# A change to a kernel

A Trainium2 kernel in raw Bass. Each change is traced through the code before it is run; then its result is given, and at the end why.

## The inputs

From the reference program:

~~~python
kernel_name = 'mk_xattn_ffn_d1_seqx_r4_77f853'
~~~

The reference program's inputs, by name, type and shape:

~~~text
x: float32 [8, 256, 256]
ctx_1024: float32 [8, 256, 256]
mask_BxS2_ik1: int32 [8, 256]
L0_ffn_w1_w: float32 [1024, 256]
L0_ffn_w1_s: float32 [1024]
L0_ffn_w2_w: float32 [1024, 256]
L0_ffn_w2_s: float32 [1024]
L0_ffn_h1_w: float32 [1024, 1024]
L0_ffn_h1_s: float32 [1024]
L0_ffn_h2_w: float32 [1024, 1024]
L0_ffn_h2_s: float32 [1024]
L0_ffn_w3_w: float32 [256, 1024]
L0_ffn_w3_s: float32 [256]
~~~

## The kernel

This version passes the check below. Parts that the changes do not touch are left out, as marked.

~~~python
from contextlib import ExitStack
import concourse.bass as bass
from concourse import mybir
F32 = mybir.dt.float32
F32R = mybir.dt.float32r
BF16 = mybir.dt.bfloat16
I32 = mybir.dt.int32
U16 = mybir.dt.uint16
ALU = mybir.AluOpType
ACT = mybir.ActivationFunctionType
RADD = bass.bass_isa.ReduceOp.add
P = 128
BATCH, SEQ, EMB, HID = 8, 256, 256, 1024
PAIR = 2
TOK = PAIR * SEQ
TILES = BATCH // PAIR
ROWS = TOK // P
EC = EMB // P
HC = HID // P
KEYS = P + SEQ
EPS = 1e-5
SCALE = float(EMB) ** -0.5
MASKED = -1.5e38
FLOOR = -1.0e37
PIECE = 1024
GU_P = 2 * EC * HID // PIECE
H_P = HC * HID // PIECE
DOWN_P = HC * EMB // PIECE
PIECES = GU_P + 2 * H_P + DOWN_P
GATE_UP_A, GATE_UP_B, HID1A, HID1B, HID1C, HID2A, HID2B, HID2C, DOWN = range(9)
HID1_CHUNKS = {HID1A: (0, 3), HID1B: (3, 5), HID1C: (5, 8)}
HID2_CHUNKS = {HID2A: (0, 3), HID2B: (3, 5), HID2C: (5, 8)}
SPANS = {GATE_UP_A: (0, GU_P // 2), GATE_UP_B: (GU_P // 2, GU_P), DOWN: (PIECES - DOWN_P, PIECES)}
SPANS.update({seg: (GU_P + a, GU_P + b) for seg, (a, b) in HID1_CHUNKS.items()})
SPANS.update({seg: (GU_P + H_P + a, GU_P + H_P + b) for seg, (a, b) in HID2_CHUNKS.items()})
RING = 6
CH = 3 * HC
def xattn_ffn(nc, x, ctx_rows_d, ctx_cols_d, mask_d, weights_d, scales_d, down_scale_d, out):
    staged_d = nc.dram_tensor("weights_staged", [PIECES, P, PIECE], F32).ap()
    x_v = x.rearrange("(t r p) d -> t p r d", p=P, r=ROWS)
    ctx_v = ctx_rows_d.rearrange("(t r p) d -> t p r d", p=P, r=ROWS)
    out_v = out.rearrange("(t r p) d -> t p r d", p=P, r=ROWS)
    stack = ExitStack()
    with stack:
        def sb(name, shape, dt=F32):
            return stack.enter_context(nc.sbuf_tensor(name, shape, dt))
        def sem(name):
            return stack.enter_context(nc.semaphore(name))
# ... lines 49 to 63 left out
        down_scale = sb("down_scale", [P, EMB])
        scales = sb("scales", [P, 4, HC])
        ident = sb("ident", [P, P])
        tri = sb("tri", [P, P])
        scaled = sb("scaled", [P, 2, EMB])
        low_sums = sb("low_sums", [P, PIECES])
        seg_flags = sb("seg_flags", [P, len(SPANS)])
        stats = sb("stats", [P, ROWS, 6])
        mean_var = sb("mean_var", [P, ROWS, 2])
        var_eps = sb("var_eps", [P, ROWS])
        rstd = sb("rstd", [P, ROWS])
        minus_half = sb("minus_half", [P, ROWS])
        row_max = sb("row_max", [P, ROWS])
# ... lines 77 to 87 left out
        att = [stack.enter_context(nc.psum_tensor(f"att{n}", [P, 512], F32)) for n in range(2)]
        ring = [stack.enter_context(nc.psum_tensor(f"ring{n}", [P, 512], F32)) for n in range(RING)]
# ... lines 90 to 97 left out
        out_stored = sem("out_stored")
        ident_made = sem("ident_made")
        idle_made = sem("idle_made")
        tri_made = sem("tri_made")
        pool_step = sem("pool_step")
        rstd_ready = sem("rstd_ready")
        flag_ready = sem("flag_ready")
        low_summed = sem("low_summed")
        q_evacuated = sem("q_evacuated")
        probs_ready = sem("probs_ready")
        xn_hi_ready = sem("xn_hi_ready")
        residual_set = sem("residual_set")
        gate_done = sem("gate_done")
# ... lines 111 to 115 left out
        maxed = sem("maxed")
# ... lines 117 to 120 left out
        probs_evac = [sem(f"probs_evac{b}") for b in range(PAIR)]
# ... lines 122 to 128 left out
        q_turned = sem("q_turned")
        scores_done = sem("scores_done")
        probs_turned = sem("probs_turned")
        attended = sem("attended")
        xn_turned = sem("xn_turned")
        gate_mm = sem("gate_mm")
        up_mm = sem("up_mm")
        hid_mm = sem("hid_mm")
        down_mm = sem("down_mm")
        def key_cols(q):
            return slice(0, P) if q == 0 else slice(P, KEYS)
        block = stack.enter_context(nc.Block())
        @block.sync
        def _(sp):
            def load_queries(t):
                for b in range(PAIR):
                    rows = slice(2 * b, 2 * b + 2)
                    sp.dma_start(x_in[:, rows], x_v[t][:, rows]).then_inc(x_loaded[b], 16)
            def load_keys(t):
                sp.dma_start(ctx_cols[:], ctx_cols_d[t]).then_inc(ctx_cols_in, 16)
            def load_mask(t):
                sp.dma_start(mask[:].bitcast(I32), mask_d[t].partition_broadcast(P)).then_inc(mask_loaded, 16)
            def load_values(t):
                sp.dma_start(ctx_rows[:], ctx_v[t]).then_inc(ctx_rows_in, 16)
            def load_next(t):
                sp.wait_ge(x_attn_done, ROWS * t)
                load_queries(t)
                load_keys(t)
                load_mask(t)
                load_values(t)
            def stage(n):
                sp.dma_start(staged_d[n], weights_d[n]).then_inc(staged[n], 16)
            def load_piece(n):
                sp.wait_ge(staged[n], 16)
                sp.dma_start(weights[:, n].bitcast(F32), staged_d[n]).then_inc(loaded[n], 16)
            def store(t):
                for r in range(ROWS):
                    sp.wait_ge(result_done, ROWS * t + r + 1)
                    sp.dma_start(out_v[t][:, r], residual[:, r]).then_inc(out_stored, 16)
            load_queries(0)
            load_keys(0)
            load_mask(0)
            stage(0)
            stage(1)
            load_values(0)
            load_piece(0)
            sp.dma_start(scales[:], scales_d).then_inc(scales_in, 16)
            load_piece(1)
            ahead = 2
            for n in range(2, 2 + ahead):
                stage(n)
            for n in range(2, PIECES):
                load_piece(n)
                if n + ahead < PIECES:
                    stage(n + ahead)
                if n == SPANS[HID1A][0]:
                    sp.dma_start(down_scale[:], down_scale_d.partition_broadcast(P)).then_inc(down_scale_in, 16)
                if n == SPANS[HID1B][0]:
                    sp.wait_ge(x_attn_done, ROWS)
                    load_queries(1)
                if n == SPANS[HID1C][1] - 1:
                    load_keys(1)
                    load_mask(1)
                    load_values(1)
            for t in range(TILES - 2):
                load_next(t + 2)
                store(t)
            for t in range(TILES - 2, TILES):
                store(t)
            sp.wait_ge(out_stored, 16 * ROWS * TILES)
        @block.gpsimd
        def _(pool):
            steps = [0]
            def chain(ins):
                ins.then_inc(pool_step, 1)
                steps[0] += 1
                pool.wait_ge(pool_step, steps[0])
            chain(nc.gpsimd.memset(ident[:], 0.0))
            nc.gpsimd.affine_select(out=ident[:], in_=ident[:], compare_op=ALU.not_equal, fill=1.0, base=0,
                                    pattern=[[-1, P]], channel_multiplier=1).then_inc(ident_made, 1)
            nc.gpsimd.memset(minus_half[:], -0.5).then_inc(ident_made, 1)
            chain(nc.gpsimd.memset(tri[:], 0.0))
            nc.gpsimd.affine_select(out=tri[:], in_=tri[:], compare_op=ALU.is_ge, fill=MASKED, base=0,
                                    pattern=[[-1, P]], channel_multiplier=1).then_inc(tri_made, 1)
            pool.wait_ge(ident_made, 2)
            def make_rstd(t, norm, rows=range(ROWS)):
                pool.wait_ge(moments, ROWS * (2 * t + norm) + rows[-1] + 1)
                cols = slice(rows[0], rows[-1] + 1)
                chain(nc.gpsimd.tensor_scalar(var_eps[:, cols], mean_var[:, cols, 1], 1.0, EPS, ALU.mult, ALU.add))
                nc.gpsimd.tensor_tensor(rstd[:, cols], var_eps[:, cols], minus_half[:, cols], op=ALU.pow
                                        ).then_inc(rstd_ready, len(rows))
            def combine_flag(seg):
                first, end = SPANS[seg]
                pool.wait_ge(low_summed, end)
                while end - first > 1:
                    h = (end - first) // 2
                    chain(nc.gpsimd.tensor_tensor(low_sums[:, first:first + h], low_sums[:, first:first + h],
                                                  low_sums[:, end - h:end], op=ALU.add))
                    end -= h
                nc.gpsimd.partition_all_reduce(seg_flags[:, seg:seg + 1], low_sums[:, first:first + 1], P, RADD
                                               ).then_inc(flag_ready, 1)
            make_rstd(0, 0, range(0, 2))
            make_rstd(0, 0, range(2, ROWS))
            make_rstd(0, 1, range(0, 2))
            combine_flag(GATE_UP_A)
            make_rstd(0, 1, range(2, ROWS))
            combine_flag(GATE_UP_B)
            combine_flag(HID1A)
            combine_flag(HID1B)
            make_rstd(1, 0)
            for seg in (HID1C, HID2A, HID2B, HID2C):
                combine_flag(seg)
            make_rstd(1, 1)
            combine_flag(DOWN)
            for t in range(2, TILES):
                make_rstd(t, 0)
                make_rstd(t, 1)
        @block.scalar
        def _(act):
            def test_piece(n):
                act.wait_ge(loaded[n], 16)
                if n:
                    act.wait_ge(low_summed, n)
                low = weights[:, n].bitcast(U16)[:, 0:2 * PIECE:2]
                nc.scalar.activation(test_out, low, ACT.Copy, accum_out=low_sums[:, n:n + 1]
                                     ).then_inc(low_summed, 1)
            def evacuate_q(t):
                for b in range(PAIR):
                    act.wait_ge(q_turned, PAIR * t + b + 1)
                    nc.scalar.activation(turned[:, b * 512:(b + 1) * 512], att[b][:], ACT.Copy, scale=SCALE
                                         ).then_inc(q_evacuated, 1)
            def exponentials(t):
                for n in range(ROWS):
                    b, cols = n // 2, key_cols(n % 2)
                    if n % 2 == 0:
                        act.wait_ge(neg_ready, PAIR * t + b + 1)
                    nc.scalar.activation(probs[:, b, cols], probs[:, b, cols], ACT.Exp, bias=neg_max[:, n:n + 1],
                                         accum_out=row_sum[:, n:n + 1]).then_inc(probs_ready, 1)
            def split_xn(t):
                for b in range(PAIR):
                    act.wait_ge(xn_turned, PAIR * t + b + 1)
                    nc.scalar.activation(xn_hi[:, :, b * SEQ:(b + 1) * SEQ],
                                         att[b][:].rearrange("p (c t) -> p c t", c=EC), ACT.Copy
                                         ).then_inc(xn_hi_ready, 1)
            def set_residual(t):
                act.wait_ge(x_attn_done, ROWS * (t + 1))
                if not isinstance(t, int) or t > 0:
                    act.wait_ge(out_stored, 16 * ROWS * t)
                nc.scalar.activation(residual[:], x_attn[:], ACT.Copy).then_inc(residual_set, 1)
            def hi_part(t, c):
                act.wait_ge(gated, HC * t + c + 1)
                nc.scalar.activation(h_hi[0][:, c], act32[:, c % 3], ACT.Copy).then_inc(hi_done, 1)
            def first_layer(t, tests=()):
                for c in range(HC + 1):
                    if c < HC:
                        act.wait_ge(gate_mm, HC * t + c + 1)
                        if c >= 2 or not isinstance(t, int) or t > 0:
                            act.wait_ge(gated, HC * t + c - 1)
                        nc.scalar.activation(gate[:, c % 2], ring[2 * c % RING][:], ACT.Silu,
                                             scale=gate_scale[:, c:c + 1]).then_inc(gate_done, 1)
                    if c >= 1:
                        hi_part(t, c - 1)
                    if c in (0, 2, 4) and tests:
                        test_piece(tests.pop(0))
            def gelu(t, layer, c):
                n = HC * (layer + 1) + c
                scale = (h1_scale, h2_scale)[layer]
                act.wait_ge(hid_mm, 2 * HC * t + HC * layer + c + 1)
                act.wait_ge(split, CH * t + n - 2)
                nc.scalar.activation(act32[:, n % 3], ring[(2 * HC + HC * layer + c) % RING][:], ACT.Gelu,
                                     scale=scale[:, c:c + 1]).then_inc(gelu_done, 1)
            def tile(t, tests=None, more=True):
                tests = tests or {}
                first_layer(t, tests.get("first layer", []))
                for layer in range(2):
                    for c in range(HC):
                        gelu(t, layer, c)
                        if (layer, c) == (0, 1):
                            set_residual(t)
                        for n in tests.get((layer, c), []):
                            test_piece(n)
                        if more and (layer, c) == (0, HID1_CHUNKS[HID1B][1] - 1):
                            evacuate_q(t + 1)
                        if more and (layer, c) == (0, HC - 1):
                            exponentials(t + 1)
                if more:
                    split_xn(t + 1)
                    load_table(1, ACT.Silu)
            def load_table(n, function):
                nc.scalar.activation(table_out[:, n:n + 1], zero_col[:], function)
            act.wait_ge(down_free, ROWS)
            load_table(0, ACT.Exp)
            evacuate_q(0)
            exponentials(0)
            act.wait_ge(probs_turned, PAIR)
            nc.scalar.activation(probs_t[:, 1], att[1][:, 0:KEYS], ACT.Copy).then_inc(probs_evac[1], 1)
            load_table(1, ACT.Silu)
            for n in range(*SPANS[GATE_UP_A]):
                test_piece(n)
            split_xn(0)
            for n in range(*SPANS[GATE_UP_B]):
                test_piece(n)
            act.wait_ge(scales_in, 16)
            tests = {"first layer": list(range(*SPANS[HID1A]))}
            after = ((0, 0), (0, 0), (0, 1), (0, 1), (0, 2), (0, 4), (0, 5), (0, 6),
                     (1, 0), (1, 1), (1, 2), (1, 3), (1, 3), (1, 5), (1, 6))
            for n, at in zip(range(SPANS[HID1B][0], PIECES), after, strict=True):
                tests.setdefault(at, []).append(n)
            tile(0, tests)
            for t in range(1, TILES - 1):
                tile(t)
            tile(TILES - 1, more=False)
        @block.vector
        def _(dve):
            def norm_stats(r, src):
                nc.vector.bn_stats(out=stats[:, r], in_=src[:, r]).then_inc(stats_step, 1)
            def wait_stats(t, norm, r):
                dve.wait_ge(stats_step, ROWS * (2 * t + norm) + r + 1)
            def norm_moments(r):
                nc.vector.bn_aggr(out=mean_var[:, r], in_=stats[:, r]).then_inc(moments, 1)
            def normalise(t, norm, src, r):
                if r % 2 == 0:
                    dve.wait_ge(moments, ROWS * (2 * t + norm) + r + 2)
                    dve.wait_ge(rstd_ready, ROWS * (2 * t + norm) + (r + 2 if isinstance(t, int) and t == 0 else ROWS))
                nc.vector.tensor_scalar(xn[:, r], src[:, r], mean_var[:, r, 0:1], rstd[:, r:r + 1],
                                        ALU.subtract, ALU.mult).then_inc(xn_ready, 1)
            def make_mask(t):
                dve.wait_ge(mask_loaded, 16 * (t + 1))
                nc.vector.tensor_scalar(mask[:], mask[:].bitcast(I32), 0.0, MASKED, ALU.is_equal, ALU.mult
                                        ).then_inc(mask_step, 1)
                dve.wait_ge(mask_step, t + 1)
                for b in range(PAIR):
                    for at in (0, KEYS - P):
                        ins = nc.vector.tensor_tensor(mask[:, b, at:at + P], mask[:, b, at:at + P], tri[:],
                                                      op=ALU.add)
                ins.then_inc(mask_made, 1)
            def wait_scores(t):
                dve.wait_ge(mask_made, t + 1)
                dve.wait_ge(scores_done, PAIR * (t + 1))
            def mask_and_max(t, b):
                for n in (2 * b, 2 * b + 1):
                    cols = key_cols(n % 2)
                    nc.vector.tensor_tensor_reduce(out=probs[:, b, cols], in0=att[b][:, cols], in1=mask[:, b, cols],
                                                   scale=1.0, scalar=FLOOR, op0=ALU.add, op1=ALU.max,
                                                   accum_out=row_max[:, n:n + 1]).then_inc(maxed, 1)
                dve.wait_ge(maxed, ROWS * t + 2 * b + 2)
                nc.vector.tensor_scalar(neg_max[:, 2 * b:2 * b + 2], row_max[:, 2 * b:2 * b + 2], -1.0, None, ALU.mult
                                        ).then_inc(neg_ready, 1)
            def evacuate_probs(t, b):
                dve.wait_ge(probs_turned, PAIR * t + b + 1)
                nc.vector.tensor_copy(probs_t[:, b], att[b][:, 0:KEYS]).then_inc(probs_evac[b], 1)
            def add_attention(t, b):
                if b == 0:
                    dve.wait_ge(probs_ready, ROWS * (t + 1))
                    nc.vector.reciprocal(inv_sum[:], row_sum[:]).then_inc(inv_ready, 1)
                    dve.wait_ge(inv_ready, t + 1)
                if b == 0 and (not isinstance(t, int) or t > 0):
                    dve.wait_ge(residual_set, t)
                dve.wait_ge(attended, PAIR * t + b + 1)
                for r in (2 * b, 2 * b + 1):
                    nc.vector.scalar_tensor_tensor(out=x_attn[:, r], in0=att[b][:, (r % 2) * EMB:][:, 0:EMB],
                                                   scalar=inv_sum[:, r:r + 1], in1=x_in[:, r],
                                                   op0=ALU.mult, op1=ALU.add).then_inc(x_attn_done, 1)
            def stats_after_attention(t, b):
                for r in (2 * b, 2 * b + 1):
                    dve.wait_ge(x_attn_done, ROWS * t + r + 1)
                    norm_stats(r, x_attn)
            def moments_after_attention(t, b):
                for r in (2 * b, 2 * b + 1):
                    wait_stats(t, 1, r)
                    norm_moments(r)
            def split_xn(t, b):
                toks = slice(b * SEQ, (b + 1) * SEQ)
                dve.wait_ge(xn_hi_ready, PAIR * t + b + 1)
                nc.vector.tensor_tensor(xn_lo[:, :, toks], att[b][:].rearrange("p (c t) -> p c t", c=EC),
                                        xn_hi[:, :, toks].bitcast(F32), op=ALU.subtract).then_inc(xn_split, 1)
            def lo_part(t, n, buf, c):
                nc.vector.tensor_tensor(h_lo[buf][:, c], act32[:, n % 3], h_hi[buf][:, c].bitcast(F32),
                                        op=ALU.subtract).then_inc(split, 1)
            def first_layer(t):
                for c in range(HC + 1):
                    if c < HC:
                        dve.wait_ge(up_mm, HC * t + c + 1)
                        dve.wait_ge(gate_done, HC * t + c + 1)
                        if not isinstance(t, int) or CH * t + c - 2 > 0:
                            dve.wait_ge(split, CH * t + c - 2)
                        nc.vector.scalar_tensor_tensor(out=act32[:, c % 3], in0=ring[(2 * c + 1) % RING][:],
                                                       scalar=up_scale[:, c:c + 1], in1=gate[:, c % 2],
                                                       op0=ALU.mult, op1=ALU.mult).then_inc(gated, 1)
                    if c >= 1:
                        dve.wait_ge(hi_done, HC * t + c)
                        lo_part(t, c - 1, 0, c - 1)
            def split_hidden(t, layer, c):
                n = HC * (layer + 1) + c
                buf = (layer + 1) % 2
                dve.wait_ge(gelu_done, 2 * HC * t + HC * layer + c + 1)
                nc.vector.tensor_copy(h_hi[buf][:, c], act32[:, n % 3]).then_inc(hi_made, 1)
                dve.wait_ge(hi_made, 2 * HC * t + HC * layer + c + 1)
                lo_part(t, n, buf, c)
            def results(t):
# ... lines 429 to 439 left out
                                            ).then_inc(result_done, 1)
            def tile(t, more=True):
                first_layer(t)
                for layer in range(2):
                    for c in range(HC):
                        at = (layer, c) if more else None
                        if at == (0, 1):
                            wait_stats(t + 1, 0, ROWS - 1)
                        if at == (0, HC - 1):
                            wait_scores(t + 1)
                        if at == (1, HID2_CHUNKS[HID2C][0]):
                            wait_stats(t + 1, 1, ROWS - 1)
                        split_hidden(t, layer, c)
                        if at == (0, 0):
                            for r in range(ROWS):
                                if r % 2 == 0:
                                    dve.wait_ge(x_loaded[r // 2], 16 * (t + 2))
                                norm_stats(r, x_in)
                        if at in ((0, 1), (1, HID2_CHUNKS[HID2C][0])):
                            for r in range(ROWS):
                                norm_moments(r)
                        if at == (0, 2):
                            for r in range(ROWS):
                                normalise(t + 1, 0, x_in, r)
                        if at == (0, 4):
                            make_mask(t + 1)
                        if at == (0, HC - 1):
                            for b in range(PAIR):
                                mask_and_max(t + 1, b)
                        if at == (1, HID2_CHUNKS[HID2A][1] - 1):
                            for b in range(PAIR):
                                evacuate_probs(t + 1, b)
                        if at == (1, HID2_CHUNKS[HID2B][1] - 1):
                            for b in range(PAIR):
                                add_attention(t + 1, b)
                                stats_after_attention(t + 1, b)
                        if at == (1, HID2_CHUNKS[HID2C][0] + 1):
                            for r in range(ROWS):
                                normalise(t + 1, 1, x_attn, r)
                if more:
                    for b in range(PAIR):
                        split_xn(t + 1, b)
                results(t)
            nc.vector.memset(zero_col[:], 0.0).then_inc(down_free, ROWS)
            nc.vector.memset(h_lo[0][:, 0].bitcast(F32), 0.0).then_inc(idle_made, 1)
            for b in range(PAIR):
                dve.wait_ge(x_loaded[b], 16)
# ... lines 487 to 514 left out
        def _(pe):
            def turn_rows(t, norm, done):
                for b in range(PAIR):
                    for r in (2 * b, 2 * b + 1):
                        pe.wait_ge(xn_ready, ROWS * (2 * t + norm) + r + 1)
                        for c in range(EC):
                            at = c * SEQ + r % 2 * P
                            ins = nc.tensor.transpose(att[b][:, at:at + P], xn[:, r, c * P:(c + 1) * P], ident[:])
                    ins.then_inc(done, 1)
            def scores(t):
                pe.wait_ge(ctx_cols_in, 16 * (t + 1))
                for b in range(PAIR):
                    pe.wait_ge(q_evacuated, PAIR * t + b + 1)
                    for q in range(2):
                        cols = key_cols(q)
                        for c in range(EC):
                            ins = nc.tensor.matmul(att[b][:, cols], q_cols[:, b, c, q * P:(q + 1) * P],
                                                   ctx_cols[:, c, b * SEQ:b * SEQ + (q + 1) * P],
                                                   start=(c == 0), stop=(c == EC - 1))
                    ins.then_inc(scores_done, 1)
            def turn_probs(t, b):
                pe.wait_ge(probs_ready, ROWS * t + 2 * b + 2)
                for n in range(KEYS // P):
                    ins = nc.tensor.transpose(att[b][:, n * P:(n + 1) * P], probs[:, b, n * P:(n + 1) * P],
                                              ident[:])
                ins.then_inc(probs_turned, 1)
            def attend(t, b):
                if b == 0:
                    pe.wait_ge(ctx_rows_in, 16 * (t + 1))
                pe.wait_ge(probs_evac[b], t + 1)
                for q in range(2):
                    for k in range(q + 1):
                        n = k + q
                        ins = nc.tensor.matmul(att[b][:, q * EMB:(q + 1) * EMB],
                                               probs_t[:, b, n * P:(n + 1) * P], ctx_rows[:, 2 * b + k],
                                               start=(k == 0), stop=(k == q))
                ins.then_inc(attended, 1)
            def gate_and_up(t, chunks, dt):
                ahead = [c for c in chunks if c < RING // 2]
                order = [(c, b, slice(b * SEQ, (b + 1) * SEQ)) for b in range(PAIR) for c in ahead]
                order += [(c, None, slice(0, TOK)) for c in chunks if c not in ahead]
                for c, b, toks in order:
                    if c == 0:
                        pe.wait_ge(xn_split, PAIR * t + b + 1)
                    elif c in ahead and b == 0:
                        pe.wait_ge(down_free, ROWS * t + 2 * c)
                    elif b is None:
                        pe.wait_ge(gated, HC * t + c - 2)
                    for which, done in ((0, gate_mm), (1, up_mm)):
                        bank = ring[(2 * c + which) % RING]
                        for k in range(EC):
                            at = ((c % 2 * 2 + which) * EC + k) * P
                            w = weights[:, c // 2, at:at + P].bitcast(dt)
                            for part in (xn_hi, xn_lo):
                                ins = nc.tensor.matmul(bank[:, toks], w, part[:, k, toks].bitcast(dt),
                                                       start=(k == 0 and part is xn_hi),
                                                       stop=(k == EC - 1 and part is xn_lo))
                        if toks.stop == TOK:
                            ins.then_inc(done, 1)
            def hidden(t, layer, chunks, dt):
                src = layer % 2
                for c in chunks:
                    if c == 0 and layer == 0:
                        pe.wait_ge(gated, HC * t + HC - 2)
                    elif c == 0:
                        pe.wait_ge(gelu_done, 2 * HC * t + HC - RING + 1)
                    elif c >= RING:
                        pe.wait_ge(gelu_done, 2 * HC * t + HC * layer + c - RING + 1)
                    bank = ring[(2 * HC + HC * layer + c) % RING]
                    for k in range(HC):
                        if c == 0:
                            pe.wait_ge(split, CH * t + HC * layer + k + 1)
                        w = weights[:, GU_P + H_P * layer + c, k * P:(k + 1) * P].bitcast(dt)
                        for part in (h_hi[src], h_lo[src]):
                            ins = nc.tensor.matmul(bank[:], w, part[:, k].bitcast(dt),
                                                   start=(k == 0 and part is h_hi[src]),
                                                   stop=(k == HC - 1 and part is h_lo[src]))
                    ins.then_inc(hid_mm, 1)
            def down(t, dt):
                last = HC - 1
                for r, chunks in ((0, range(last)), (1, range(last)), (0, (last,)), (1, (last,)),
                                  (2, range(HC)), (3, range(HC))):
                    bank = ring[(4 * HC + r) % RING]
                    if r < 2 and chunks[0] == 0:
                        pe.wait_ge(gelu_done, 2 * HC * t + 2 * HC - RING + 1 + r)
                    for k in chunks:
                        if r == 0:
                            pe.wait_ge(split, CH * t + 2 * HC + k + 1)
                        n, at = divmod(k * EMB, PIECE)
                        w = weights[:, GU_P + 2 * H_P + n, at:at + EMB].bitcast(dt)
                        for part in (h_hi[0], h_lo[0]):
                            ins = nc.tensor.matmul(bank[:, 0:EMB], part[:, k, r * P:(r + 1) * P].bitcast(dt), w,
                                                   start=(k == 0 and part is h_hi[0]),
                                                   stop=(k == last and part is h_lo[0]))
                    if chunks[-1] == last:
                        ins.then_inc(down_mm, 1)
            def segment(seg, products):
                pe.wait_ge(flag_ready, seg + 1)
                flag = pe.value_load(seg_flags[0:1, seg:seg + 1].bitcast(I32), min_val=0, max_val=2**31 - 1)
                with pe.If(flag == 0):
                    products(F32R)
                with pe.Else():
                    products(F32)
            def tile(t, more=True):
                def hidden_segment(seg, layer, span):
                    segment(seg, lambda dt: hidden(t, layer, range(*span), dt))
                segment(GATE_UP_A, lambda dt: gate_and_up(t, range(HC // 2), dt))
                segment(GATE_UP_B, lambda dt: gate_and_up(t, range(HC // 2, HC), dt))
                hidden_segment(HID1A, 0, HID1_CHUNKS[HID1A])
                hidden_segment(HID1B, 0, HID1_CHUNKS[HID1B])
                if more:
                    turn_rows(t + 1, 0, q_turned)
                hidden_segment(HID1C, 0, HID1_CHUNKS[HID1C])
                if more:
                    scores(t + 1)
                hidden_segment(HID2A, 1, HID2_CHUNKS[HID2A])
                if more:
                    for b in range(PAIR):
                        turn_probs(t + 1, b)
                hidden_segment(HID2B, 1, HID2_CHUNKS[HID2B])
                if more:
                    for b in range(PAIR):
                        attend(t + 1, b)
                hidden_segment(HID2C, 1, HID2_CHUNKS[HID2C])
                if more:
                    turn_rows(t + 1, 1, xn_turned)
                segment(DOWN, lambda dt: down(t, dt))
            def stay_busy(n):
                for _ in range(n):
                    nc.tensor.matmul(ring[RING - 1][:], h_lo[0][:, 0, 0:P], h_lo[0][:, 0], start=True, stop=True)
            pe.wait_ge(idle_made, 1)
            stay_busy(10)
            pe.wait_ge(ident_made, 2)
            turn_rows(0, 0, q_turned)
            scores(0)
            stay_busy(2)
            turn_probs(0, 0)
            stay_busy(1)
            turn_probs(0, 1)
            for b in range(PAIR):
                attend(0, b)
            stay_busy(13)
            turn_rows(0, 1, xn_turned)
            stay_busy(2)
            for t in range(TILES - 1):
                tile(t)
            tile(TILES - 1, more=False)
def kernel(**inputs):
    import numpy as np
    import concourse.bacc as bacc
    from concourse.bass_utils import run_bass_kernel_spmd
    def chunked(w, chunks):
        w = np.asarray(w)
        return w.reshape(chunks, -1, w.shape[1] // P, P).transpose(0, 3, 2, 1)
    x = np.asarray(inputs["x"]).reshape(BATCH * SEQ, EMB)
    ctx = np.asarray(inputs["ctx_1024"])
    key_mask = np.asarray(inputs["mask_BxS2_ik1"])
    gate_up = np.stack([chunked(inputs["L0_ffn_w1_w"], HC), chunked(inputs["L0_ffn_w2_w"], HC)], axis=2)
    gate_up = gate_up.reshape(GU_P, 2, P, PIECE // 2).transpose(0, 2, 1, 3).reshape(GU_P, P, PIECE)
    hidden = [chunked(inputs[f"L0_ffn_h{n}_w"], HC).reshape(H_P, P, PIECE) for n in (1, 2)]
    down = chunked(inputs["L0_ffn_w3_w"], 1).reshape(P, DOWN_P, PIECE).transpose(1, 0, 2)
    scales = np.stack([np.asarray(inputs[f"L0_ffn_{n}_s"]).reshape(HC, P).T for n in ("w1", "w2", "h1", "h2")], axis=1)
    arrays = {
        "in_x": x,
        "in_ctx_rows": ctx.reshape(BATCH * SEQ, EMB),
        "in_ctx_cols": ctx.reshape(TILES, TOK, EC, P).transpose(0, 3, 2, 1),
        "in_mask": np.concatenate([key_mask[:, 0:P], key_mask], axis=1).reshape(TILES, PAIR * KEYS),
        "in_weights": np.concatenate([gate_up, *hidden, down]),
        "in_scales": scales,
        "in_down_scale": np.asarray(inputs["L0_ffn_w3_s"]),
    }
    arrays = {k: np.ascontiguousarray(a) for k, a in arrays.items()}
    nc = bacc.Bacc("TRN2", target_bir_lowering=False, num_devices=1)
    args = [nc.dram_tensor(k, a.shape, mybir.dt.from_np(a.dtype), kind="ExternalInput").ap() for k, a in arrays.items()]
    out = nc.dram_tensor("out_dram", (BATCH * SEQ, EMB), F32, kind="ExternalOutput").ap()
    xattn_ffn(nc, *args, out)
    results = run_bass_kernel_spmd(nc, [arrays], core_ids=[0])
    return results.results[0]["out_dram"].reshape(BATCH, SEQ, EMB)
~~~

## The check

Each version is built for the chip and then run in the instruction-level simulator with its race detector on. The run must end, and the outputs must be finite and agree with the reference within bounds. A version can fail by a data race, a semaphore race, a deadlock, NaN or inf, wrong values, a read of memory that it has not written, or a refusal by the build. The simulator fills memory that was never written with NaN and refuses most reads of bytes that still belong to an earlier tile.

## Change 1, to the kernel above

~~~diff
--- before.py
+++ after.py
@@ -8,7 +8,7 @@
 U16 = mybir.dt.uint16
 ALU = mybir.AluOpType
 ACT = mybir.ActivationFunctionType
-RADD = bass.bass_isa.ReduceOp.add
+AXIS = mybir.AxisListType
 P = 128
 BATCH, SEQ, EMB, HID = 8, 256, 256, 1024
 PAIR = 2
@@ -27,12 +27,11 @@
 H_P = HC * HID // PIECE
 DOWN_P = HC * EMB // PIECE
 PIECES = GU_P + 2 * H_P + DOWN_P
-GATE_UP_A, GATE_UP_B, HID1A, HID1B, HID1C, HID2A, HID2B, HID2C, DOWN = range(9)
-HID1_CHUNKS = {HID1A: (0, 3), HID1B: (3, 5), HID1C: (5, 8)}
-HID2_CHUNKS = {HID2A: (0, 3), HID2B: (3, 5), HID2C: (5, 8)}
-SPANS = {GATE_UP_A: (0, GU_P // 2), GATE_UP_B: (GU_P // 2, GU_P), DOWN: (PIECES - DOWN_P, PIECES)}
-SPANS.update({seg: (GU_P + a, GU_P + b) for seg, (a, b) in HID1_CHUNKS.items()})
-SPANS.update({seg: (GU_P + H_P + a, GU_P + H_P + b) for seg, (a, b) in HID2_CHUNKS.items()})
+HID1_CHUNKS = ((0, 3), (3, 5), (5, 8))
+HID2_CHUNKS = ((0, 3), (3, 5), (5, 8))
+GATE_UP_A, GATE_UP_B, HID1A, HID1B, HID1C, HID2A, HID2B, LAST = range(8)
+FLAG_ENDS = (2, 4, 7, 9, 12, 15, 17, PIECES)
+FLAG_PIECES = tuple(zip((0, *FLAG_ENDS), FLAG_ENDS))
 RING = 6
 CH = 3 * HC
 def xattn_ffn(nc, x, ctx_rows_d, ctx_cols_d, mask_d, weights_d, scales_d, down_scale_d, out):
@@ -67,7 +66,9 @@
         tri = sb("tri", [P, P])
         scaled = sb("scaled", [P, 2, EMB])
         low_sums = sb("low_sums", [P, PIECES])
-        seg_flags = sb("seg_flags", [P, len(SPANS)])
+        seg_flags = sb("seg_flags", [P, len(FLAG_PIECES)])
+        flag_out = sb("flag_out", [P, 2])
+        ones = sb("ones", [P, P])
         stats = sb("stats", [P, ROWS, 6])
         mean_var = sb("mean_var", [P, ROWS, 2])
         var_eps = sb("var_eps", [P, ROWS])
@@ -101,6 +102,8 @@
         tri_made = sem("tri_made")
         pool_step = sem("pool_step")
         rstd_ready = sem("rstd_ready")
+        ones_made = sem("ones_made")
+        flag_mm = sem("flag_mm")
         flag_ready = sem("flag_ready")
         low_summed = sem("low_summed")
         q_evacuated = sem("q_evacuated")
@@ -135,6 +138,13 @@
         up_mm = sem("up_mm")
         hid_mm = sem("hid_mm")
         down_mm = sem("down_mm")
+        def flag_bank(flag):
+            first, end = FLAG_PIECES[flag]
+            if flag == GATE_UP_A:
+                return ring[4][:, 0:end - first]
+            if flag <= HID1C:
+                return att[0][:, 0:end - first]
+            return att[1][:, KEYS:KEYS + end - first]
         def key_cols(q):
             return slice(0, P) if q == 0 else slice(P, KEYS)
         block = stack.enter_context(nc.Block())
@@ -167,26 +177,26 @@
                     sp.dma_start(out_v[t][:, r], residual[:, r]).then_inc(out_stored, 16)
             load_queries(0)
             load_keys(0)
+            stage(0)
             load_mask(0)
-            stage(0)
             stage(1)
+            load_piece(0)
             load_values(0)
-            load_piece(0)
+            stage(2)
+            load_piece(1)
             sp.dma_start(scales[:], scales_d).then_inc(scales_in, 16)
-            load_piece(1)
+            stage(3)
             ahead = 2
-            for n in range(2, 2 + ahead):
-                stage(n)
             for n in range(2, PIECES):
                 load_piece(n)
                 if n + ahead < PIECES:
                     stage(n + ahead)
-                if n == SPANS[HID1A][0]:
+                if n == FLAG_PIECES[HID1A][0]:
                     sp.dma_start(down_scale[:], down_scale_d.partition_broadcast(P)).then_inc(down_scale_in, 16)
-                if n == SPANS[HID1B][0]:
+                if n == FLAG_PIECES[HID1B][0]:
                     sp.wait_ge(x_attn_done, ROWS)
                     load_queries(1)
-                if n == SPANS[HID1C][1] - 1:
+                if n == FLAG_PIECES[HID1C][1] - 1:
                     load_keys(1)
                     load_mask(1)
                     load_values(1)
@@ -210,6 +220,7 @@
             chain(nc.gpsimd.memset(tri[:], 0.0))
             nc.gpsimd.affine_select(out=tri[:], in_=tri[:], compare_op=ALU.is_ge, fill=MASKED, base=0,
                                     pattern=[[-1, P]], channel_multiplier=1).then_inc(tri_made, 1)
+            nc.gpsimd.memset(ones[:], 1.0).then_inc(ones_made, 1)
             pool.wait_ge(ident_made, 2)
             def make_rstd(t, norm, rows=range(ROWS)):
                 pool.wait_ge(moments, ROWS * (2 * t + norm) + rows[-1] + 1)
@@ -217,30 +228,11 @@
                 chain(nc.gpsimd.tensor_scalar(var_eps[:, cols], mean_var[:, cols, 1], 1.0, EPS, ALU.mult, ALU.add))
                 nc.gpsimd.tensor_tensor(rstd[:, cols], var_eps[:, cols], minus_half[:, cols], op=ALU.pow
                                         ).then_inc(rstd_ready, len(rows))
-            def combine_flag(seg):
-                first, end = SPANS[seg]
-                pool.wait_ge(low_summed, end)
-                while end - first > 1:
-                    h = (end - first) // 2
-                    chain(nc.gpsimd.tensor_tensor(low_sums[:, first:first + h], low_sums[:, first:first + h],
-                                                  low_sums[:, end - h:end], op=ALU.add))
-                    end -= h
-                nc.gpsimd.partition_all_reduce(seg_flags[:, seg:seg + 1], low_sums[:, first:first + 1], P, RADD
-                                               ).then_inc(flag_ready, 1)
             make_rstd(0, 0, range(0, 2))
             make_rstd(0, 0, range(2, ROWS))
             make_rstd(0, 1, range(0, 2))
-            combine_flag(GATE_UP_A)
             make_rstd(0, 1, range(2, ROWS))
-            combine_flag(GATE_UP_B)
-            combine_flag(HID1A)
-            combine_flag(HID1B)
-            make_rstd(1, 0)
-            for seg in (HID1C, HID2A, HID2B, HID2C):
-                combine_flag(seg)
-            make_rstd(1, 1)
-            combine_flag(DOWN)
-            for t in range(2, TILES):
+            for t in range(1, TILES):
                 make_rstd(t, 0)
                 make_rstd(t, 1)
         @block.scalar
@@ -307,7 +299,7 @@
                             set_residual(t)
                         for n in tests.get((layer, c), []):
                             test_piece(n)
-                        if more and (layer, c) == (0, HID1_CHUNKS[HID1B][1] - 1):
+                        if more and (layer, c) == (0, HID1_CHUNKS[1][1] - 1):
                             evacuate_q(t + 1)
                         if more and (layer, c) == (0, HC - 1):
                             exponentials(t + 1)
@@ -323,16 +315,19 @@
             act.wait_ge(probs_turned, PAIR)
             nc.scalar.activation(probs_t[:, 1], att[1][:, 0:KEYS], ACT.Copy).then_inc(probs_evac[1], 1)
             load_table(1, ACT.Silu)
-            for n in range(*SPANS[GATE_UP_A]):
+            for n in range(*FLAG_PIECES[GATE_UP_A]):
                 test_piece(n)
             split_xn(0)
-            for n in range(*SPANS[GATE_UP_B]):
+            act.wait_ge(flag_mm, GATE_UP_A + 1)
+            nc.scalar.activation(flag_out[0:1], flag_bank(GATE_UP_A)[0:1], ACT.Copy,
+                                 accum_out=seg_flags[0:1, GATE_UP_A:GATE_UP_A + 1]).then_inc(flag_ready, 1)
+            for n in range(*FLAG_PIECES[GATE_UP_B]):
                 test_piece(n)
             act.wait_ge(scales_in, 16)
-            tests = {"first layer": list(range(*SPANS[HID1A]))}
-            after = ((0, 0), (0, 0), (0, 1), (0, 1), (0, 2), (0, 4), (0, 5), (0, 6),
-                     (1, 0), (1, 1), (1, 2), (1, 3), (1, 3), (1, 5), (1, 6))
-            for n, at in zip(range(SPANS[HID1B][0], PIECES), after, strict=True):
+            tests = {"first layer": list(range(*FLAG_PIECES[HID1A]))}
+            after = ((0, 0), (0, 0), (0, 1), (0, 1), (0, 2), (0, 3), (0, 4), (0, 5), (0, 6), (0, 7),
+                     (1, 0), (1, 0), (1, 1), (1, 1), (1, 2))
+            for n, at in zip(range(FLAG_PIECES[HID1B][0], PIECES), after, strict=True):
                 tests.setdefault(at, []).append(n)
             tile(0, tests)
             for t in range(1, TILES - 1):
@@ -405,8 +400,14 @@
             def lo_part(t, n, buf, c):
                 nc.vector.tensor_tensor(h_lo[buf][:, c], act32[:, n % 3], h_hi[buf][:, c].bitcast(F32),
                                         op=ALU.subtract).then_inc(split, 1)
+            def take_flag(flag):
+                dve.wait_ge(flag_mm, flag + 1)
+                nc.vector.tensor_reduce(seg_flags[0:1, flag:flag + 1], flag_bank(flag)[0:1], axis=AXIS.X, op=ALU.add
+                                        ).then_inc(flag_ready, 1)
             def first_layer(t):
                 for c in range(HC + 1):
+                    if t == 0 and c == 6:
+                        take_flag(HID1A)
                     if c < HC:
                         dve.wait_ge(up_mm, HC * t + c + 1)
                         dve.wait_ge(gate_done, HC * t + c + 1)
@@ -415,6 +416,8 @@
                         nc.vector.scalar_tensor_tensor(out=act32[:, c % 3], in0=ring[(2 * c + 1) % RING][:],
                                                        scalar=up_scale[:, c:c + 1], in1=gate[:, c % 2],
                                                        op0=ALU.mult, op1=ALU.mult).then_inc(gated, 1)
+                    if t == 0 and c == 0:
+                        take_flag(GATE_UP_B)
                     if c >= 1:
                         dve.wait_ge(hi_done, HC * t + c)
                         lo_part(t, c - 1, 0, c - 1)
@@ -443,11 +446,15 @@
                 for layer in range(2):
                     for c in range(HC):
                         at = (layer, c) if more else None
+                        for flag, before in ((HID1B, (0, 2)), (HID1C, (0, 4)), (HID2A, (0, 7)), (HID2B, (1, 2)),
+                                             (LAST, (1, 4))):
+                            if t == 0 and at == before:
+                                take_flag(flag)
                         if at == (0, 1):
                             wait_stats(t + 1, 0, ROWS - 1)
                         if at == (0, HC - 1):
                             wait_scores(t + 1)
-                        if at == (1, HID2_CHUNKS[HID2C][0]):
+                        if at == (1, HID2_CHUNKS[2][0]):
                             wait_stats(t + 1, 1, ROWS - 1)
                         split_hidden(t, layer, c)
                         if at == (0, 0):
@@ -455,7 +462,7 @@
                                 if r % 2 == 0:
                                     dve.wait_ge(x_loaded[r // 2], 16 * (t + 2))
                                 norm_stats(r, x_in)
-                        if at in ((0, 1), (1, HID2_CHUNKS[HID2C][0])):
+                        if at in ((0, 1), (1, HID2_CHUNKS[2][0])):
                             for r in range(ROWS):
                                 norm_moments(r)
                         if at == (0, 2):
@@ -466,14 +473,14 @@
                         if at == (0, HC - 1):
                             for b in range(PAIR):
                                 mask_and_max(t + 1, b)
-                        if at == (1, HID2_CHUNKS[HID2A][1] - 1):
+                        if at == (1, HID2_CHUNKS[0][1] - 1):
                             for b in range(PAIR):
                                 evacuate_probs(t + 1, b)
-                        if at == (1, HID2_CHUNKS[HID2B][1] - 1):
+                        if at == (1, HID2_CHUNKS[1][1] - 1):
                             for b in range(PAIR):
                                 add_attention(t + 1, b)
                                 stats_after_attention(t + 1, b)
-                        if at == (1, HID2_CHUNKS[HID2C][0] + 1):
+                        if at == (1, HID2_CHUNKS[2][0] + 1):
                             for r in range(ROWS):
                                 normalise(t + 1, 1, x_attn, r)
                 if more:
@@ -608,37 +615,79 @@
                                                    stop=(k == last and part is h_lo[0]))
                     if chunks[-1] == last:
                         ins.then_inc(down_mm, 1)
-            def segment(seg, products):
-                pe.wait_ge(flag_ready, seg + 1)
-                flag = pe.value_load(seg_flags[0:1, seg:seg + 1].bitcast(I32), min_val=0, max_val=2**31 - 1)
-                with pe.If(flag == 0):
+            def segment(flag, products):
+                pe.wait_ge(flag_ready, flag + 1)
+                value = pe.value_load(seg_flags[0:1, flag:flag + 1].bitcast(I32), min_val=0, max_val=2**31 - 1)
+                with pe.If(value == 0):
                     products(F32R)
                 with pe.Else():
                     products(F32)
+            def sum_flag(flag):
+                first, end = FLAG_PIECES[flag]
+                pe.wait_ge(low_summed, end)
+                nc.tensor.matmul(flag_bank(flag), ones[:], low_sums[:, first:end], start=True, stop=True
+                                 ).then_inc(flag_mm, 1)
+            def first_tile():
+                gate_up = lambda flag, chunks: segment(flag, lambda dt: gate_and_up(0, chunks, dt))
+                hid1 = lambda flag, *chunks: segment(flag, lambda dt: hidden(0, 0, chunks, dt))
+                hid2 = lambda flag, *chunks: segment(flag, lambda dt: hidden(0, 1, chunks, dt))
+                gate_up(GATE_UP_A, (0, 1, 2))
+                sum_flag(GATE_UP_B)
+                gate_up(GATE_UP_A, (3,))
+                gate_up(GATE_UP_B, (4, 5))
+                sum_flag(HID1A)
+                gate_up(GATE_UP_B, (6, 7))
+                hid1(HID1A, 0, 1)
+                sum_flag(HID1B)
+                hid1(HID1A, 2)
+                hid1(HID1B, 3)
+                sum_flag(HID1C)
+                hid1(HID1B, 4)
+                pe.wait_ge(flag_ready, HID1C + 1)
+                turn_rows(1, 0, q_turned)
+                hid1(HID1C, 5, 6)
+                pe.wait_ge(q_evacuated, 2 * PAIR)
+                sum_flag(HID2A)
+                hid1(HID1C, 7)
+                scores(1)
+                hid2(HID2A, 0, 1)
+                sum_flag(HID2B)
+                hid2(HID2A, 2)
+                for b in range(PAIR):
+                    turn_probs(1, b)
+                hid2(HID2B, 3)
+                sum_flag(LAST)
+                hid2(HID2B, 4)
+                pe.wait_ge(flag_ready, LAST + 1)
+                for b in range(PAIR):
+                    attend(1, b)
+                hid2(LAST, 5, 6, 7)
+                turn_rows(1, 1, xn_turned)
+                segment(LAST, lambda dt: down(0, dt))
             def tile(t, more=True):
-                def hidden_segment(seg, layer, span):
-                    segment(seg, lambda dt: hidden(t, layer, range(*span), dt))
-                segment(GATE_UP_A, lambda dt: gate_and_up(t, range(HC // 2), dt))
-                segment(GATE_UP_B, lambda dt: gate_and_up(t, range(HC // 2, HC), dt))
-                hidden_segment(HID1A, 0, HID1_CHUNKS[HID1A])
-                hidden_segment(HID1B, 0, HID1_CHUNKS[HID1B])
+                def hidden_segment(layer, span):
+                    segment(LAST, lambda dt: hidden(t, layer, range(*span), dt))
+                segment(LAST, lambda dt: gate_and_up(t, range(HC // 2), dt))
+                segment(LAST, lambda dt: gate_and_up(t, range(HC // 2, HC), dt))
+                hidden_segment(0, (0, 3))
+                hidden_segment(0, (3, 5))
                 if more:
                     turn_rows(t + 1, 0, q_turned)
-                hidden_segment(HID1C, 0, HID1_CHUNKS[HID1C])
+                hidden_segment(0, (5, 8))
                 if more:
                     scores(t + 1)
-                hidden_segment(HID2A, 1, HID2_CHUNKS[HID2A])
+                hidden_segment(1, (0, 3))
                 if more:
                     for b in range(PAIR):
                         turn_probs(t + 1, b)
-                hidden_segment(HID2B, 1, HID2_CHUNKS[HID2B])
+                hidden_segment(1, (3, 5))
                 if more:
                     for b in range(PAIR):
                         attend(t + 1, b)
-                hidden_segment(HID2C, 1, HID2_CHUNKS[HID2C])
+                hidden_segment(1, (5, 8))
                 if more:
                     turn_rows(t + 1, 1, xn_turned)
-                segment(DOWN, lambda dt: down(t, dt))
+                segment(LAST, lambda dt: down(t, dt))
             def stay_busy(n):
                 for _ in range(n):
                     nc.tensor.matmul(ring[RING - 1][:], h_lo[0][:, 0, 0:P], h_lo[0][:, 0], start=True, stop=True)
@@ -655,8 +704,11 @@
                 attend(0, b)
             stay_busy(13)
             turn_rows(0, 1, xn_turned)
+            pe.wait_ge(ones_made, 1)
+            sum_flag(GATE_UP_A)
             stay_busy(2)
-            for t in range(TILES - 1):
+            first_tile()
+            for t in range(1, TILES - 1):
                 tile(t)
             tile(TILES - 1, more=False)
 def kernel(**inputs):
~~~

### Trace

1. The hunks, in order:
   - Constants: `SPANS` becomes `FLAG_PIECES`, and `LAST` replaces HID2C and DOWN.
   - Buffers: `seg_flags` shrinks to 8 columns, and `flag_out` [P,2] and `ones` [P,P] are added.
   - Semaphores: `ones_made` and `flag_mm`.
   - `flag_bank`: ring[4], att[0], or att[1] from column KEYS.
   - SP: stages and loads are reordered.
   - Pool: `ones` memset added, `combine_flag` removed.
   - ACT: reads flag 0, and the piece tests move.
   - DVE: `take_flag` at seven places.
   - PE: `sum_flag`, `first_tile`, and later tiles use only LAST.

2. Constants. GU_P = 4, H_P = 8, DOWN_P = 2, PIECES = 22. FLAG_PIECES is (0,2),(2,4),(4,7),(7,9),(9,12),(12,15),(15,17),(17,22). Hidden chunks 0-2, 3-4 and 5-7 map to pieces 4-6, 7-8 and 9-11, then 12-14, 15-16 and 17-19, with down at 20-21. `after` has 15 entries for pieces 7..21, so `strict=True` holds. The new SBUF growth is about half a KiB per partition.

3. SP. Is any piece staged twice or loaded unstaged? Stages 0,1,2,3 come before the loop. Trip n=2 stages 4, and trip n=19 stages 21. Each load waits `staged[n]`. `load_queries(1)` still waits `x_attn_done` 4, and keys, mask and values for tile 1 follow it. Nothing is lost.

4. Operands. `nc.tensor.matmul(flag_bank(flag), ones[:], low_sums[:, first:end], ...)` is fp32 [P,P] by [P,2..5] into PSUM. `ones` is waited on through `ones_made`, and `low_sums` through `low_summed >= end`. The sums are non-negative, so a zero total means all low halves are zero. ACT and DVE read one partition of PSUM and write `seg_flags` in SBUF, as those engines may.

5. Flag 0, in ring[4]. `stay_busy` writes ring[5] only. Chunk 2 of the first layer is the next writer of ring[4], inside `segment(GATE_UP_A, ...)`, which waits `flag_ready` 1, the increment attached to the ACT read. Can a DVE increment satisfy that wait instead? DVE's first needs `flag_mm` 2, which PE issues after it. The two sources are ordered.

6. Flags 1 to 4, in att[0]. Flag 1 follows chunks 0-2, whose waits reached `xn_split` 2, so DVE has read att[0] and att[1]. Flag 2 follows a segment that waited `flag_ready` 2, flag 3 one that waited 3, and flag 4 one that waited 4. Then `pe.wait_ge(flag_ready, HID1C + 1)` is 5 and stands before `turn_rows(1, 0, ...)`. Att[0] is closed by that wait.

7. Deadlock in the first layer. Flag 1 needs `low_summed` 4, which ACT reaches before tile(0). DVE takes it after `gated` 1, the increment that lets chunk 3 go. Flag 2 needs piece 6, tested at c=4 after `gated` 4, and chunks 4 and 5 are already issued by then. DVE takes it before c=6, while PE's chunks 6 and 7 need `gated` 4 and 5. No cycle.

8. Deadlock in the hidden layers.
   - HID1B needs pieces 7 and 8 at (0,0), hence `hid_mm` 1. Two chunks have been issued.
   - HID1C needs piece 11 at (0,2), hence `hid_mm` 3. Four have been issued.
   - HID2A needs piece 14 at (0,5), hence `hid_mm` 6. Seven have been issued. `q_evacuated` 4 comes after gelu (0,4).
   - HID2B needs piece 16 at (0,7), before `exponentials(1)`.
   - LAST needs piece 21 at (1,2), hence `hid_mm` 11. Twelve have been issued.
   - DVE takes LAST before (1,4), and `attend(1, b)` waits for it.

   Every wait can be met.

9. Flag 5 (HID2A), in att[1][:, 384:387]. The q data there was read, by `pe.wait_ge(q_evacuated, 2 * PAIR)`. PE then goes on with `hid1(HID1C, 7)` and `scores(1)`. DVE reads the flag in `take_flag(HID2A)` before (0,7). Does anything hold `scores(1)` until that read ends? Its waits are `ctx_cols_in` 32 and `q_evacuated` 3 and 4. Chunk 7 waits `gelu_done` 2. The first wait on `flag_ready` 6 is in `hid2(HID2A, 0, 1)`, after scores. So PE writes att[1][:, 0:384] with no order against the DVE read of att[1][0:1, 384:387]. The bytes are disjoint, but the bank and quadrant 0 are the same. The Trainium skill's PSUM page says a TensorE write and a VectorE read of one bank and quadrant collide even at disjoint columns, and must be guarded by bank.

10. Flag 6 (HID2B). PE writes att[1][:, 384:386] after two HID2 chunks. Chunk 0 waits `split` up to 16, the end of DVE's (0,7) split. DVE then starts `mask_and_max(1, b)`, which reads att[1][:, 0:384]. `sum_flag(HID2B)` waits only `low_summed` 17, an ACT event before the exponentials, and no wait on `maxed` or `neg_ready` precedes it. This pair is unordered too, across all four quadrants.

11. The same shape occurs twice more. `turn_probs(1, 1)` writes att[1] with no wait on `flag_ready` 7 while DVE may be taking HID2B. `sum_flag(LAST)` writes columns 384:389 with no wait on `probs_evac[1]` while `evacuate_probs(1, 1)` may read. Before `attend`, where the bytes would overlap, `flag_ready` 8 is waited for. Does `start=True` break a sum? Each accumulation group on att[1] has ended in PE program order, so clearing the bits does no harm.

12. Later tiles choose F32R or F32 from LAST, which covers pieces 17..21 alone. Weights inexact only in pieces 0..16 would take the wrong branch. Inputs of one kind give all flags alike, so this is probably not visible in values. The body of `results` is partly left out, and nothing here rests on it.

13. Weighing. Waits, counts, spaces and flag bytes close. What remains is the unordered sharing of bank att[1] between PE and DVE, first met at `scores(1)` against `take_flag(HID2A)`, then at `sum_flag(HID2B)` against `mask_and_max`. No byte overlaps, so the version would pass if PSUM were judged by bytes only. Since bank conflicts count as races in this check, the forecast is a race on att[1].

Verdict before the run: it fails with a data race (chance of passing: 42 in 100).

### Result

The version failed with a data race.

~~~text
PsumBankConflict: PSUM bank conflict (core 0): PE WRITE(att1) and the earlier DVE READ(att1) both use PSUM bank 1, partitions 0-31, and nothing orders them: the earlier instruction is DVE instruction #101 and engine PE is only synchronized with DVE instructions through #89.
Prior Instruction I-919 : DVE TensorReduce wait:S[flag_mm]>=6 out=[dt.float32@seg_flags_set+5:[[8, 1], [1, 1]]] in=[dt.float32@att1_set+384:[[512, 1], [1, 3]]] op=AluOpType.add axis=AxisListType.X  update:S[flag_ready]++1
Current Instruction I-2305 :  PE Matmult wait:S[q_evacuated]>=4 out=[dt.float32@att1_set:[[512, 128], [1, 128]]] in=[dt.float32@ctx_cols_set+256:[[1024, 128], [1, 128]], dt.float32@turned_set+512:[[1024, 128], [1, 128]]] start_tensor_calc=True stop_tensor_calc=False tile_size=(128, 128) tile_position=(0, 0) 
~~~

## Trying a fix

Step 9 found this: DVE #101, I-919, is `take_flag(HID2A)`; PE I-2305 is the first att1 matmul of `scores(1)`; PE knows DVE only through #89. Steps 10 and 11 name three sibling pairs on att1. Each PE write needs a wait on the preceding DVE read.

~~~diff
--- before.py
+++ after.py
@@ -650,11 +650,15 @@
                 sum_flag(HID2A)
                 hid1(HID1C, 7)
+                pe.wait_ge(flag_ready, HID2A + 1)
                 scores(1)
                 hid2(HID2A, 0, 1)
+                pe.wait_ge(maxed, 2 * ROWS)
                 sum_flag(HID2B)
                 hid2(HID2A, 2)
+                pe.wait_ge(flag_ready, HID2B + 1)
                 for b in range(PAIR):
                     turn_probs(1, b)
                 hid2(HID2B, 3)
+                pe.wait_ge(probs_evac[1], 2)
                 sum_flag(LAST)
                 hid2(HID2B, 4)
~~~

The waits put all four PE writes of att1 after the DVE reads: `flag_ready` 6, `maxed` 8, `flag_ready` 7 and `probs_evac[1]` 2. The risk is a cycle. DVE takes HID2A before `wait_scores`, ends the maxima after chunk 7 and the scores, takes HID2B after chunk 1 of the second hidden layer, and evacuates after chunk 2. PE has issued each of these beforehand. The count of `maxed` for tile 0 rests on left-out lines, likely 4. Chance of passing: 88 in 100.

The patched version passed the check.

The run confirms that the four waits order every pair on att1 that the check judges and that no deadlock follows; the patched version was not run on a chip. The patch cures the fault. It gives up overlap: `scores(1)`, both `turn_probs` and two flag sums now wait for DVE reads that they did not wait for before, and the wait on `flag_ready` 7 also holds `turn_probs(1, 0)`, which writes att[0] only. No run tested one wait alone.

## Why change 1 failed

The Trainium skill's PSUM page gives the deciding rule: a bank and quadrant may not be shared unordered by two engines, even at disjoint columns.

In the passing kernel `combine_flag` made the flags on Pool, so att[1] held no flag and the ACT evacuation wait was enough before `scores(1)`.

The PSUM page measures this kind of pair as a collision with wrong reads, so on a chip the run would end with a collision error and the flag could be read wrong if the two overlap in time; it was not run there.

The trace in hindsight. Step 9 decided it, and the message bears it out. The result settles the doubt left in step 13, whether PSUM is judged by bytes only: it is judged by bank. The three further places in steps 10 and 11 are not named by the message; the code leaves them unordered, and the patched version closes each, with `maxed` 8, `flag_ready` 7 and `probs_evac[1]` 2. Step 12's remark that later tiles test only pieces 17..21 still holds in the patched version; no run with weights inexact only in earlier pieces is shown. Its supposition about the inputs was a guess, and nothing rested on it.

To carry over. When a change parks a small result in spare columns of a PSUM bank in use, list every access by another engine to that bank and quadrant, and find a wait between each pair, whichever comes first, even where no byte overlaps.
